# A change to a kernel

A Trainium2 kernel in raw Bass. Each change is traced through the code before it is run; then its result is given, and at the end why.

## The inputs

From the reference program:

~~~python
kernel_name = 'mk_early_fusion_d2_tok_img512_r4_e7622a'
~~~

The reference program's inputs, by name, type and shape:

~~~text
x: float32 [16, 3, 96, 96]
txt: float32 [16, 512, 128]
L0_tok_w: float32 [128, 768]
L0_tok_b: float32 [128]
L0_attn_W1: float32 [128, 640]
L0_attn_b1: float32 [640]
L0_attn_W2: float32 [256, 128]
L0_attn_b2: float32 [128]
L0_attn_gamma: float32 [2, 128]
L0_attn_beta: float32 [2, 128]
L0_attn_norm_scale: float32 []
L0_ffn_W_router: float32 [128, 32]
L0_ffn_b_router: float32 [32]
L0_ffn_W_up: float32 [8, 128, 341]
L0_ffn_b_up: float32 [8, 341]
L0_ffn_W_down: float32 [32, 341, 128]
L0_ffn_b_down: float32 [32, 128]
L1_attn_Wqkv: float32 [384, 128]
L1_attn_gamma: float32 [384]
L1_attn_beta: float32 [384]
L1_attn_Wproj: float32 [128, 128]
L1_attn_bproj: float32 [128]
L1_ffn_ln_scale: float32 [128]
L1_ffn_ln_bias: float32 [128]
L1_ffn_shared_in_w: float32 [512, 128]
L1_ffn_shared_out_w: float32 [128, 256]
L1_ffn_shared_out_b: float32 [128]
L1_ffn_expert_in_w: float32 [512, 128]
L1_ffn_expert_out_weight: float32 [8, 128, 256]
L1_ffn_expert_out_bias: float32 [8, 128]
L1_ffn_group_gate_w: float32 [2, 128]
L1_ffn_expert_gate_w: float32 [8, 128]
L1_ffn_group_bias: float32 [2]
L1_ffn_expert_bias: float32 [8]
~~~

## The kernel

This version passes the check below. Parts that the changes do not touch are left out, as marked.

~~~python
import concourse.bass as bass
from concourse import mybir
from contextlib import ExitStack
import numpy as np
F32 = mybir.dt.float32
BF16 = mybir.dt.bfloat16
I32 = mybir.dt.int32
F32R = mybir.dt.float32r
ALU = mybir.AluOpType
ACT = mybir.ActivationFunctionType
AX = mybir.AxisListType
B = 16
P = 128
TEXT = 512
PATCHES = 36
S = TEXT + PATCHES
NT = B * S
HALF = S // 2
# ... lines 19 to 22 left out
NGRP = 4
SEG = NT // NGRP
SEGP = -(-SEG // 32) * 32
TOPK = NT // NE
BLK = 8
CUTS = 2
# ... lines 29 to 43 left out
TILES = -(-NT // CH) * CT
CHUNKS = TILES // CT
NTP = TILES * P
# ... lines 47 to 51 left out
    at = 0
# ... lines 53 to 60 left out
LN_TOTALS = {"centred": lambda n: 8 * NGRP, "evacuated": lambda n: 8 * NGRP, "squared": lambda n: 2 * NGRP,
             "var": lambda n: NGRP, "std": lambda n: NGRP * n, "rstd": lambda n: 3 * NGRP * n,
             "bc": lambda n: 4 * NGRP * n, "scaled": lambda n: 4 * NGRP * n, "joined": lambda n: 4 * NGRP * (n - 1), "eps": lambda n: n}
# ... lines 64 to 67 left out
def layernorm(nc, k, H, XN, variants, tag, gain=None):
    sets = NGRP
    with ExitStack() as st:
        sb = lambda n, s, d: st.enter_context(nc.sbuf_tensor(f"{tag}_{n}", s, d))
        ps = lambda n, s: st.enter_context(nc.psum_tensor(f"{tag}_{n}", s, F32))
        nv = len(variants)
        sq = [sb(f"square{g}", [P, S], F32) for g in range(NGRP)]
        rstd = [sb(f"rstd{v}", [P, HALF], F32) for v in range(nv)]
        rstd_parts = [[[sb(f"rstd{v}{part}{i}", [P, HALF], F32R) for part in range(2)] for v in range(nv)] for i in range(2)]
        eps = [sb(f"eps{v}", [P, 1], F32) for v in range(nv)]
        xc_ps = [ps(f"centred{j}", [P, 512]) for j in range(3)]
        var_ps = ps("var", [P, 512])
        bc_ps = [ps(f"bcast{j}", [P, 2, 512]) for j in range(2)]
        centred, evacuated, squared, var_done, std_done, rstd_done, bc_done, scaled, joined, eps_set = (
            k["ln_sems"][n][0] for n in LN_TOTALS)
        (centred0, evacuated0, squared0, var0, std0, rstd0, bc0, scaled0, joined0, eps0) = (k["ln_sems"][n][1] for n in LN_TOTALS)
        for n, total in LN_TOTALS.items():
            k["ln_sems"][n][1] += total(nv)
        for_h = [sb(f"for_h{g}", [P, S], F32) for g in range(NGRP)] if nv == 2 else None
        block = st.enter_context(nc.Block())
        def tokens(t, i, g, j):
            at = (g * NGRP + i) * S + j * HALF
            return t[:, at:at + HALF]
        def whole(t, i, g):
            at = (g * NGRP + i) * S
            return t[:, at:at + S]
        @block.tensor
        def _(pe):
            def center(i, n):
                c = 8 * i + n
                if c >= 3:
                    pe.wait_ge(evacuated, evacuated0 + c - 2)
                nc.tensor.matmul(xc_ps[c % 3][:, 0:HALF], k["center"][:], tokens(H, i, n // 2, n % 2),
                                 start=True, stop=True).then_inc(centred, 1)
# ... lines 102 to 110 left out
                        last = nc.tensor.matmul(var_ps[32 * g:32 * g + 32, 0:HALF], k["mean_rows"][:, j, :],
                                                sq[g][:, j * HALF:(j + 1) * HALF], start=j == 0, stop=j == 1)
# ... lines 113 to 122 left out
                        last = nc.tensor.matmul(bc_ps[m % 2][:, j, 0:HALF], k["pick_wide"][:, g, j, :],
                                                rstd_parts[i % 2][v][part][:], start=part == 0, stop=part == 1)
# ... lines 125 to 155 left out
            def square(i, g):
                pool.wait_ge(evacuated, evacuated0 + 8 * i + 2 * g + 2)
                if i > 0:
                    pool.wait_ge(var_done, var0 + i)
                nc.gpsimd.tensor_tensor(sq[g][:], whole(XN, i, g), whole(XN, i, g), ALU.mult).then_inc(squared, 1)
# ... lines 161 to 214 left out
        sem = lambda n: nc.alloc_semaphore(f"in_{n}")
# ... lines 216 to 221 left out
        img_in, text_in, const_in, embedded, evacuated, bias_in, cut, laid = (
            sem(n) for n in ("image", "text", "const", "embedded", "evacuated", "bias", "cut", "laid"))
        half = B * PATCHES // 2
        Hb = H[:, 0:NT].rearrange("p (b s) -> p b s", b=B)
        block = st.enter_context(nc.Block())
# ... lines 227 to 248 left out
        def _(act):
            for name, src in consts:
                act.dma_start(k[name][:], x[src]).then_inc(const_in, 16)
            act.wait_ge(const_in, 16 * len(consts))
            at, _ = COLS["tok_b"]
            for j in range(2):
                act.wait_ge(embedded, j + 1)
                nc.scalar.activation(Hb[:, 8 * j:8 * j + 8, 0:PATCHES],
                                     emb[j][:, 0:half].rearrange("p (b s) -> p b s", b=8),
                                     ACT.Identity, bias=k["cols"][:, at:at + 1]).then_inc(evacuated, 1)
        @block.tensor
        def _(pe):
            pe.wait_ge(img_in, 32)
            for j in range(2):
                for t in range(TOK_K):
                    last = nc.tensor.matmul(emb[j][:, 0:half], tok_w[:, t, :], patches[:, t, j * half:(j + 1) * half],
                                            start=t == 0, stop=t == TOK_K - 1)
                last.then_inc(embedded, 1)
# ... lines 267 to 281 left out
                nc.vector.tensor_scalar(k["pick_wide"][:, g], k["pick_row"][:], 0.0, None, ALU.mult).then_inc(cut, 1)
            dve.wait_ge(cut, 6 + NGRP)
            for g in range(NGRP):
                nc.vector.tensor_copy(k["pick_wide"][32 * g:32 * g + 32, g], k["pick_row"][32 * g:32 * g + 32])
    nc.clear_and_free_semaphores([img_in, text_in, const_in, embedded, evacuated, bias_in, cut, laid])
def gated_attention(nc, k, x, H, HN, moe_d):
    used = []
    with ExitStack() as st:
        sb = lambda n, s, d=F32: st.enter_context(nc.sbuf_tensor(f"ga_{n}", s, d))
        ps = lambda n, s: st.enter_context(nc.psum_tensor(f"ga_{n}", s, F32))
        sem = lambda n: used.append(nc.alloc_semaphore(f"ga_{n}")) or used[-1]
        cos = sb("cos", [P, 3, S])
        sin = sb("sin", [P, 3, 2, S])
        GAP = 32
# ... lines 296 to 321 left out
        met, hs_low, qk_low, w_cut = sem("met"), sem("hs_low"), sem("qk_low"), sem("w_cut")
# ... lines 323 to 340 left out
        block = st.enter_context(nc.Block())
# ... lines 342 to 666 left out
        sb = lambda n, s, d=F32: st.enter_context(nc.sbuf_tensor(n, s, d))
# ... lines 668 to 684 left out
def router_norm(nc, k, H, XN, T, PR, keys, desc, half_expert):
    sets = NGRP
    NB32 = SEGP // 32
    first_block = [i * S // 32 for i in range(sets)] + [NB32]
    with ExitStack() as st:
        sb = lambda n, s, d=F32: st.enter_context(nc.sbuf_tensor(f"ln2_{n}", s, d))
        ps = lambda n, s: st.enter_context(nc.psum_tensor(f"ln2_{n}", s, F32))
# ... lines 692 to 695 left out
        sq = [sb(f"square{g}", [P, S]) for g in range(NGRP)]
        rstd = sb("rstd", [P, HALF])
        rstd_parts = [[sb(f"rstd{part}{i}", [P, HALF], F32R) for part in range(2)] for i in range(2)]
        eps = sb("eps", [P, 1])
        xc_ps = [ps(f"centred{j}", [P, 512]) for j in range(2)]
        var_ps = ps("var", [P, 512])
        bc_ps = [ps(f"bcast{j}", [P, 2, 512]) for j in range(2)]
# ... lines 703 to 705 left out
        block = st.enter_context(nc.Block())
        def tokens(t, i, g, j):
            at = (g * NGRP + i) * S + j * HALF
            return t[:, at:at + HALF]
        def whole(t, i, g):
            at = (g * NGRP + i) * S
            return t[:, at:at + S]
# ... lines 713 to 722 left out
        def _(pe):
            def center(i, n):
                c = 8 * i + n
                if c >= 2:
                    pe.wait_ge(evacuated, c - 1)
                nc.tensor.matmul(xc_ps[c % 2][:, 0:HALF], k["center"][:], tokens(H, i, n // 2, n % 2),
                                 start=True, stop=True).then_inc(centred, 1)
            def variance(i):
# ... lines 731 to 738 left out
                        last = nc.tensor.matmul(var_ps[32 * g:32 * g + 32, 0:HALF], k["mean_rows"][:, j, :],
                                                sq[g][:, j * HALF:(j + 1) * HALF], start=j == 0, stop=j == 1)
                last.then_inc(var_done, 1)
            def broadcast(i, g):
                m = 4 * i + g
                if g == 0:
                    pe.wait_ge(rstd_done, 3 * i + 3)
                if m >= 2:
                    pe.wait_ge(scaled, m - 1)
                for j in range(2):
                    for half in range(2):
                        last = nc.tensor.matmul(bc_ps[m % 2][:, j, 0:HALF], k["pick_wide"][:, g, j, :],
                                                rstd_parts[i % 2][half][:], start=half == 0, stop=half == 1)
                last.then_inc(bc_done, 1)
# ... lines 753 to 825 left out
        def _(pool):
            def square(i, g):
                pool.wait_ge(evacuated, 8 * i + 2 * g + 2)
                if i > 0:
                    pool.wait_ge(var_done, i)
                nc.gpsimd.tensor_tensor(sq[g][:], whole(XN, i, g), whole(XN, i, g), ALU.mult).then_inc(squared, 1)
# ... lines 832 to 850 left out
        def _(dve):
# ... lines 852 to 856 left out
            def invert(i):
                dve.wait_ge(std_done, i + 1)
                nc.vector.reciprocal(rstd[:], rstd[:]).then_inc(rstd_done, 1)
                dve.wait_ge(rstd_done, 3 * i + 1)
                part_high, part_low = rstd_parts[i % 2]
                nc.vector.tensor_copy(part_high[:], rstd[:]).then_inc(rstd_done, 1)
                dve.wait_ge(rstd_done, 3 * i + 2)
                nc.vector.tensor_tensor(part_low[:], rstd[:], part_high[:], ALU.subtract).then_inc(rstd_done, 1)
            def scale(i):
                for g in range(NGRP):
                    m = 4 * i + g
                    dve.wait_ge(bc_done, m + 1)
                    if g % 2 == 0:
                        dve.wait_ge(squared, 2 * i + g // 2 + 1)
                    nc.vector.tensor_tensor(
                        whole(XN, i, g).rearrange("p (a b) -> p a b", a=2),
                        whole(XN, i, g).rearrange("p (a b) -> p a b", a=2),
                        bc_ps[m % 2][:, :, 0:HALF], ALU.mult).then_inc(scaled, 1)
# ... lines 875 to 879 left out
            def total(i):
                dve.wait_ge(exps, i + 1)
                link(nc.vector.tensor_reduce(at(sm, i), blocks(i), AX.X, ALU.add))
                link(nc.vector.reciprocal(at(rs, i), at(sm, i)))
                dve.sem_inc(summed, 1)
# ... lines 885 to 916 left out
def choose_tokens(nc, k, x, XN, T, PR, keys, desc, half_expert, rows_d, slots_d, gather_idx, scatter_idx, used):
    with ExitStack() as st:
        sb = lambda n, s, d=F32: st.enter_context(nc.sbuf_tensor(f"ct_{n}", s, d))
        ps = lambda n, s: st.enter_context(nc.psum_tensor(f"ct_ps_{n}", s, F32))
        sem = lambda n: used.append(nc.alloc_semaphore(f"ct_s_{n}")) or used[-1]
# ... lines 922 to 944 left out
        high = sb("high", [P, CUTS, BLK])
# ... lines 946 to 968 left out
        SCALE = 2.0 ** 40
# ... lines 970 to 978 left out
        block = st.enter_context(nc.Block())
# ... lines 980 to 1113 left out
        def _(act):
# ... lines 1115 to 1120 left out
            for c in range(CUTS):
                last = nc.scalar.activation(above[:, c * WIDE:(c + 1) * WIDE], PR[:, c * WIDE:(c + 1) * WIDE], ACT.Sign, bias=neg_thr[:],
                                            scale=SCALE, accum_out=balance[:, c:c + 1])
# ... lines 1124 to 1132 left out
        def _(pe):
            def total(i, counted, summed):
                pe.wait_ge(counted, i + 1)
                nc.tensor.matmul(tot[:, 0:1], k["same_expert"][:], cnt[:], start=True, stop=True).then_inc(summed, 1)
# ... lines 1137 to 1166 left out
        def _(sp):
            whole = SEG // 32
# ... lines 1169 to 1199 left out
def run_experts(nc, k, x, gather_idx, scatter_idx, rows_d, y_d):
    with ExitStack() as st:
        sb = lambda n, s, d=F32: st.enter_context(nc.sbuf_tensor(f"ex_{n}", s, d))
        ps = lambda n, s: st.enter_context(nc.psum_tensor(f"ex_ps_{n}", s, F32))
        sem = lambda n: st.enter_context(nc.semaphore(f"ex_s_{n}"))
# ... lines 1205 to 1223 left out
        turned, xt_out, up_done, hid_done, down_done, tile_done, y_out, y_free, padded, shared = (
            sem(n) for n in ("turned", "xt_out", "up_done", "hid_done", "down_done", "tile_done", "y_out", "y_free", "padded", "shared"))
        sums = y_d.rearrange("c r d -> (c r) d")
        block = st.enter_context(nc.Block())
# ... lines 1228 to 1241 left out
        def _(pool):
            of = {t: e for e in range(NE) for t in fresh[e]}
            confirmed = [0]
            def gather(t):
                nc.gpsimd.indirect_dma_start(out=rows[t % NR][:], out_offset=None, in_=rows_d,
                                             in_offset=bass.IndirectOffsetOnAxis(ap=gather_idx[:, t:t + 1], axis=0)).then_inc(landed[of[t] % RING], 16)
            def confirm(until):
# ... lines 1249 to 1251 left out
                if n > 0:
                    pool.sem_inc(y_free, n)
# ... lines 1254 to 1269 left out
        def _(pe):
# ... lines 1271 to 1286 left out
            def project_down(e):
# ... lines 1288 to 1302 left out
                else:
                    pe.wait_ge(tile_done, last_tile[e] + 1)
                    pe.sem_inc(down_done, 1)
# ... lines 1306 to 1313 left out
        def _(act):
            at, _ = COLS["up_b"]
            act.wait_ge(padded, 1)
            for e in range(NE):
                act.wait_ge(turned, e + 1)
                n = len(fresh[e]) * P
                nc.scalar.activation(xt[:, fresh[e][0] * P:fresh[e][0] * P + n], xt_ps[e % 2][:, 0:n], ACT.Copy).then_inc(xt_out, 1)
                if e >= 2:
                    act.wait_ge(down_done, e - 1)
                for f, (_, m) in enumerate(FT):
                    act.wait_ge(up_done, 3 * e + f + 1)
                    bias = k["cols"][0:m, at + e // 4 * 3 + f:at + e // 4 * 3 + f + 1]
                    nc.scalar.activation(hid[e % 2][0:m, f, P:P + TOPK], up_ps[0:m, f, 0:TOPK], ACT.Silu, bias=bias).then_inc(hid_done, 1)
# ... lines 1327 to 1350 left out
def add_rows(nc, k, H, y_d):
    with ExitStack() as st:
        sem = lambda n: st.enter_context(nc.semaphore(f"ar_{n}"))
        NBUF = 4
        rows = [[st.enter_context(nc.sbuf_tensor(f"ar_rows{p}{q}", [P, 5, P], F32)) for q in range(2)] for p in range(NBUF)]
        out_ps = [st.enter_context(nc.psum_tensor(f"ar_ps{p}", [P, 2, 512], F32)) for p in range(NBUF)]
        turned, summed, joined = sem("turned"), sem("summed"), sem("joined")
        loaded = [sem(f"loaded{p}") for p in range(NBUF)]
        tail = S - 4 * P
        block = st.enter_context(nc.Block())
        @block.sync
        def _(sp):
            sp.sem_inc(turned, NBUF)
            with sp.Fori(0, B // NBUF) as i:
                for p in range(NBUF):
                    c = NBUF * i + p
                    sp.wait_ge(turned, c + 1)
                    for q in range(2):
                        at = c * S
                        sp.dma_start(rows[p][q][:, 0:4, :], y_d[q][bass.ds(at, 4 * P), :].rearrange("(t p) d -> p t d", p=P)).then_inc(loaded[p], 16)
                        sp.dma_start(rows[p][q][0:tail, 4, :], y_d[q][bass.ds(at + 4 * P, tail), :]).then_inc(loaded[p], 16)
        @block.gpsimd
        def _(pool):
            with pool.Fori(0, B // NBUF) as i:
                for p in range(NBUF):
                    pool.wait_ge(loaded[p], 64 * i + 64)
                    for n, t in ((P, slice(0, 4)), (tail, slice(4, 5))):
                        last = nc.gpsimd.tensor_tensor(rows[p][0][0:n, t], rows[p][0][0:n, t], rows[p][1][0:n, t], ALU.add)
                    last.then_inc(joined, 1)
        @block.tensor
        def _(pe):
            pe.sem_inc(summed, NBUF)
            with pe.Fori(0, B // NBUF) as i:
                for p in range(NBUF):
                    c = NBUF * i + p
                    pe.wait_ge(joined, c + 1)
                    pe.wait_ge(summed, c + 1)
                    for t in range(4):
                        nc.tensor.transpose(out_ps[p][:, 0, t * P:(t + 1) * P], rows[p][0][:, t, :], k["ident"][:])
                    nc.tensor.transpose(out_ps[p][:, 1, 0:tail], rows[p][0][0:tail, 4, :], k["ident"][0:tail, 0:tail]).then_inc(turned, 1)
        @block.vector
        def _(dve):
            with dve.Fori(0, B // NBUF) as i:
                for p in range(NBUF):
                    c = NBUF * i + p
                    dve.wait_ge(turned, NBUF + c + 1)
                    for at, n, bank in ((0, 4 * P, 0), (4 * P, tail, 1)):
                        hb = H[:, bass.ds(c * S + at, n)]
                        last = nc.vector.tensor_tensor(hb, hb, out_ps[p][:, bank, 0:n], ALU.add)
# ... lines 1400 to 1405 stand in the diff
        QKV = sb("qkv", [P, 3, NT])
# ... lines 1407 to 1450 stand in the diff
            act.sem_inc(kept, NQ)
            with act.Fori(0, B // NQ) as i:
# ... lines 1453 to 1459 stand in the diff
            act.wait_ge(stats_done, 1)
# ... lines 1461 to 1521 stand in the diff
        sem = lambda n: st.enter_context(nc.semaphore(f"at_s_{n}"))
        QA = 256
        QR = S - 2 * QA
        KT = 5
        STEPS = 2 * KT
        TAIL = S - 4 * P
        AGAIN = 64
        TWICE = AGAIN + TAIL
        LAST = STEPS - 1
        qs = sb("qs", [P, S], BF16)
        vs = sb("vs", [P, 4 * P + TWICE], BF16)
        vsum = [sb(f"vsum{m}", [P, 1]) for m in range(3)]
        ks = [sb(f"ks{m}", [P, S], BF16) for m in range(3)]
        qm = [sb(f"qm{m}", [P, HEADS, S], BF16) for m in range(3)]
        vv = [sb(f"vv{m}", [P, KT, 2 * P], BF16) for m in range(3)]
        spare = k["down_b3"][:, 0:8 * QA].rearrange("p (h g n) -> p h g n", h=2, g=2)
# ... lines 1538 to 1543 left out
        w3 = sb("w3", [P, 3, P], BF16)
# ... lines 1545 to 1548 left out
        slot = [st.enter_context(nc.psum_tensor(f"at_slot{n}", [P, 2, 512], F32)) for n in range(3)]
        out_ps = [st.enter_context(nc.psum_tensor(f"at_out{j}", [P, 512], F32)) for j in range(2)]
        (w_in, cut, q_rect, k_rect, v_rect, q_lift, k_lift, v_lift, q_spiked, q_ready, k_ready, v_ready, sum_ready, s_ps, by_dve, by_act,
         o_done, vt_ps, v_pos, v_neg, out_relu, out_lift, out_spiked, proj_ps, resid, ready, met, met_act, met_pe) = (sem(n) for n in (
            "w_in", "cut", "q_rect", "k_rect", "v_rect", "q_lift", "k_lift", "v_lift", "q_spiked", "q_ready", "k_ready", "v_ready", "sum_ready",
            "scores", "by_dve", "by_act", "o_done", "vt", "v_pos", "v_neg", "out_relu", "out_lift", "out_spiked", "proj", "resid", "ready",
            "met", "met_act", "met_pe"))
# ... lines 1556 to 1559 left out
        block = st.enter_context(nc.Block())
        def raw(c, b):
            return QKV[:, c, bass.ds(b * S, S)]
# ... lines 1563 to 1582 left out
        def _(sp):
            sp.dma_start(w, x["wproj"]).then_inc(w_in, 16)
            sp.dma_start(headmask[:], x["headmask"]).then_inc(w_in, 16)
        @block.tensor
        def _(pe):
            def score(b, m, T, half, first=False):
# ... lines 1589 to 1598 left out
                pe.sem_inc(met_pe, 1)
# ... lines 1600 to 1609 left out
            def weigh(b, m, T):
# ... lines 1611 to 1619 left out
                pe.sem_inc(met_pe, 1)
# ... lines 1621 to 1670 left out
        def _(act):
            def clip_high(b, m, T, first=False):
# ... lines 1673 to 1677 left out
                act.sem_inc(met_act, 1)
                if T < LAST:
                    r = TWICE if T == 4 else P
                    nc.scalar.activation(to[0:r], of[0:r], ACT.Relu, bias=four[0:r], scale=-1.0).then_inc(by_act, 1)
                else:
                    nc.scalar.activation(to[:, :, 0:2 * QR * KT], of[:, :, 0:2 * QR * KT], ACT.Relu, bias=four[:], scale=-1.0).then_inc(by_act, 1)
# ... lines 1684 to 1689 left out
            def rectify(b, c, done):
                nc.scalar.activation(raw(c, b), raw(c, b), ACT.Relu, bias=up_shift[:, c:c + 1], scale=up_scale[:, c:c + 1]).then_inc(done, 1)
            def out_rectify(b, m, j):
# ... lines 1693 to 1696 left out
                act.sem_inc(met_act, 1)
# ... lines 1698 to 1721 left out
        def lift(eng, dst, of, by):
            return eng.tensor_scalar(dst, of, by, MAGIC, ALU.mult, ALU.add)
# ... lines 1724 to 1819 left out
                nc.vector.scalar_tensor_tensor(hb, out_ps[j][:, 0:width(j)], k["cols"][:, at:at + 1], hb, ALU.add, ALU.add).then_inc(resid, 1)
# ... lines 1821 to 1866 left out
def last_ffn(nc, k, x, H, out):
    with ExitStack() as st:
        sb = lambda n, s, d=F32: st.enter_context(nc.sbuf_tensor(f"ff_{n}", s, d))
        F = sb("tokens", [P, NTP])
# ... lines 1871 to 1873 left out
        high = {n: sb(f"{n}_high", s, F32R) for n, s in shapes.items()}
        low = {n: sb(f"{n}_low", s, F32R) for n, s in shapes.items()}
        last_norm(nc, k, x, H, F, GL, high, low)
        mix_experts(nc, k, H, F, GL, high, low, out)
def last_norm(nc, k, x, H, F, GL, high, low):
    sets = NGRP
    a, eps_value = 1.0 + 1e-5, 1e-10
    groups = [(t, min(16, TILES - t)) for t in range(0, TILES, 16)]
    with ExitStack() as st:
        sb = lambda n, s, d=F32: st.enter_context(nc.sbuf_tensor(f"ln4_{n}", s, d))
        ps = lambda n, s: st.enter_context(nc.psum_tensor(f"ln4_{n}", s, F32))
        sem = lambda n: st.enter_context(nc.semaphore(f"ln4_s_{n}"))
        sq = [sb(f"square{g}", [P, S]) for g in range(NGRP)]
        rstd = sb("rstd", [P, HALF])
        rstd_parts = [[sb(f"rstd{part}{i}", [P, HALF], F32R) for part in range(2)] for i in range(2)]
        eps = sb("eps", [P, 1])
        gates = sb("gates", [P, 32])
        weights = {n: sb(n, list(t.shape)) for n, t in high.items()}
        xc_ps = [ps(f"centred{j}", [P, 512]) for j in range(2)]
        var_ps = ps("var", [P, 512])
        bc_ps = [ps(f"bcast{j}", [P, 2, 512]) for j in range(2)]
        logits_ps = [ps("logits_ps", [P, 512]), var_ps]
        centred, evacuated, squared, var_done, std_done, rstd_done, bc_done, scaled, eps_set = (
            sem(n) for n in ("centred", "evacuated", "squared", "var", "std", "rstd", "bc", "scaled", "eps"))
        gates_in, loaded, affine, gated, turned, split, padded = (sem(n) for n in ("gates_in", "loaded", "affine", "gated", "turned", "split", "padded"))
        block = st.enter_context(nc.Block())
        def tokens(t, i, g, j):
            at = (i * NGRP + g) * S + j * HALF
            return t[:, at:at + HALF]
        def whole(t, i, g):
            at = (i * NGRP + g) * S
            return t[:, at:at + S]
        @block.sync
        def _(sp):
            for name in weights:
                sp.dma_start(weights[name][:], x[name]).then_inc(loaded, 16)
            sp.wait_ge(padded, 1)
            sp.dma_start(gates[:, 0:10], x["gates"]).then_inc(gates_in, 16)
            sp.wait_ge(loaded, 16 * len(weights))
            sp.wait_ge(gates_in, 16)
        @block.tensor
        def _(pe):
            def center(i, n):
                c = 8 * i + n
                if c >= 2:
                    pe.wait_ge(evacuated, c - 1)
                nc.tensor.matmul(xc_ps[c % 2][:, 0:HALF], k["center"][:], tokens(H, i, n // 2, n % 2),
                                 start=True, stop=True).then_inc(centred, 1)
            def variance(i):
# ... lines 1923 to 1930 left out
                        last = nc.tensor.matmul(var_ps[32 * g:32 * g + 32, 0:HALF], k["mean_rows"][:, j, :],
                                                sq[g][:, j * HALF:(j + 1) * HALF], start=j == 0, stop=j == 1)
                last.then_inc(var_done, 1)
            def broadcast(i, g):
                m = 4 * i + g
                if g == 0:
                    pe.wait_ge(rstd_done, 3 * i + 3)
                if m >= 2:
                    pe.wait_ge(scaled, m - 1)
                for j in range(2):
                    for part in range(2):
                        last = nc.tensor.matmul(bc_ps[m % 2][:, j, 0:HALF], k["pick_wide"][:, g, j, :],
                                                rstd_parts[i % 2][part][:], start=part == 0, stop=part == 1)
                last.then_inc(bc_done, 1)
            def gate(n):
                t, count = groups[n]
# ... lines 1947 to 1978 left out
        def _(act):
            def bend(i, g):
                act.wait_ge(scaled, 4 * i + g + 1)
                at, bt = COLS["ln_scale"][0], COLS["ln_bias"][0]
                nc.scalar.activation(whole(F, i, g), whole(F, i, g), ACT.Identity, bias=k["cols"][:, bt:bt + 1],
                                     scale=k["cols"][:, at:at + 1]).then_inc(affine, 1)
# ... lines 1985 to 2006 left out
        def _(pool):
# ... lines 2008 to 2011 left out
            def square(i, g):
                pool.wait_ge(evacuated, 8 * i + 2 * g + 2)
                if i > 0:
                    pool.wait_ge(var_done, i)
                nc.gpsimd.tensor_tensor(sq[g][:], whole(F, i, g), whole(F, i, g), ALU.mult).then_inc(squared, 1)
# ... lines 2017 to 2033 left out
        def _(dve):
            def invert(i):
                dve.wait_ge(std_done, i + 1)
                nc.vector.reciprocal(rstd[:], rstd[:]).then_inc(rstd_done, 1)
                dve.wait_ge(rstd_done, 3 * i + 1)
                part_high, part_low = rstd_parts[i % 2]
                nc.vector.tensor_copy(part_high[:], rstd[:]).then_inc(rstd_done, 1)
                dve.wait_ge(rstd_done, 3 * i + 2)
                nc.vector.tensor_tensor(part_low[:], rstd[:], part_high[:], ALU.subtract).then_inc(rstd_done, 1)
            def scale(i):
                for g in range(NGRP):
                    m = 4 * i + g
                    dve.wait_ge(bc_done, m + 1)
                    if g % 2 == 0:
                        dve.wait_ge(squared, 2 * i + g // 2 + 1)
                    nc.vector.tensor_tensor(
                        whole(F, i, g).rearrange("p (a b) -> p a b", a=2),
                        whole(F, i, g).rearrange("p (a b) -> p a b", a=2),
                        bc_ps[m % 2][:, :, 0:HALF], ALU.mult).then_inc(scaled, 1)
            def turn(n):
                t, count = groups[n]
# ... lines 2055 to 2067 left out
def mix_experts(nc, k, H, F, GL, high, low, out):
    with ExitStack() as st:
        sb = lambda n, s, d=F32: st.enter_context(nc.sbuf_tensor(f"mx_{n}", s, d))
        sem = lambda n: st.enter_context(nc.semaphore(f"mx_s_{n}"))
# ... lines 2072 to 2074 left out
        es, tmp, pr, sel = (sb(n, [P, TILES, 4]) for n in ("chosen", "tmp", "probs", "sel"))
        beats = sb("beats", [P, TILES, 6])
        step, shifted, exps, counted = (sem(n) for n in ("step", "shifted", "exps", "counted"))
# ... lines 2078 to 2090 left out
        high_done, low_done, f_high, f_low, stored, met = (sem(n) for n in ("high", "low", "f_high", "f_low", "stored", "met"))
# ... lines 2092 to 2108 left out
        def _(sp):
            with sp.Fori(0, CHUNKS - 1) as c:
                sp.wait_ge(added, 2 * c + 3)
                sp.sem_inc(met, 1)
                sp.dma_start(out[:, bass.ds(c * CH, CH)], H[:, bass.ds(c * CH, CH)]).then_inc(stored, 16)
            sp.wait_ge(added, 2 * (CHUNKS - 1) + 3)
            sp.dma_start(out[:, (CHUNKS - 1) * CH:NT], H[:, (CHUNKS - 1) * CH:NT]).then_inc(stored, 16)
            sp.wait_ge(stored, 16 * CHUNKS)
        @block.tensor
        def _(pe):
            def project(c, p, s):
# ... lines 2120 to 2125 left out
                for ps, at in ((a_ps, 0), (b_ps, 2)):
                    for f in range(2):
                        cols = slice((at + f) * P, (at + f + 1) * P)
# ... lines 2129 to 2131 left out
            def experts(c, p, t):
                if t == 0:
                    pe.wait_ge(low_done, 2 * c + 1)
                tokens = slice(t * P, (t + 1) * P)
                for a in range(2):
                    pe.wait_ge(weighed, 6 * c + 2 * t + a + 1)
                    for f in range(2):
                        cols = slice(a * 512, (a + 1) * 512)
# ... lines 2140 to 2172 left out
            pe.sem_inc(cnt_ps, 1)
# ... lines 2174 to 2178 left out
        def _(act):
            def swish(c, s):
                act.wait_ge(projected, 2 * c + 1 + (s == "S"))
                nc.scalar.activation(silu[s][:], a_ps[:, :, 0:CH], ACT.Silu).then_inc(silu_done, 1)
            def body(c, p, first, final):
# ... lines 2184 to 2186 left out
                nc.scalar.activation(cnt_t[:], r_ps[0:NEX + 1, 0:CH], ACT.Copy).then_inc(cnt_out, 1)
# ... lines 2188 to 2195 left out
        def _(pool):
            def keep(c):
                pool.wait_ge(cnt_ps, c + 1)
                nc.gpsimd.tensor_copy(cnt_b[:], cnt[:, bass.ds(c * CT, CT), :]).then_inc(cnt_kept, 1)
            def f_low_part(c, p):
                pool.wait_ge(f_high, c + 1)
                nc.gpsimd.tensor_tensor(f_parts[p][1][:], F[:, bass.ds(c * CH, CH)], f_parts[p][0][:], ALU.subtract).then_inc(f_low, 1)
            def hid_low_part(c, p, s):
                pool.wait_ge(high_done, 2 * c + 1 + (s == "S"))
                nc.gpsimd.tensor_tensor(h[s][p][1][:], hid[s][:], h[s][p][0][:], ALU.subtract).then_inc(low_done, 1)
# ... lines 2206 to 2217 left out
            pool.wait_ge(counted, 3)
            loop(pool, body)
        @block.vector
        def _(dve):
            def f_high_part(c, p):
                if not (isinstance(c, int) and c < 2):
                    dve.wait_ge(projected, 2 * c - 2)
                nc.vector.tensor_copy(f_parts[p][0][:], F[:, bass.ds(c * CH, CH)]).then_inc(f_high, 1)
# ... lines 2226 to 2260 left out
            def route():
# ... lines 2262 to 2269 left out
                nc.vector.tensor_tensor(tmp[:], GL[:, :, 6:10], wide(s, 4), ALU.mult)
                link(nc.vector.tensor_tensor(es[:], GL[:, :, 2:6], wide(ns, 4), ALU.mult))
                link(nc.vector.tensor_tensor(es[:], es[:], tmp[:], ALU.add))
                link(nc.vector.tensor_reduce(mx[:], es[:], AX.X, ALU.max))
                nc.vector.tensor_tensor(es[:], es[:], wide(mx, 4), ALU.subtract).then_inc(shifted, 1)
                dve.wait_ge(exps, 1)
                link(nc.vector.tensor_reduce(tot[:], es[:], AX.X, ALU.add))
                link(nc.vector.reciprocal(tot[:], tot[:]))
# ... lines 2278 to 2286 left out
                nc.vector.tensor_tensor(sel[:, :, 1], won[0], won[3], ALU.subtract)
                link(nc.vector.tensor_tensor(sel[:, :, 0], won[0], won[1], ALU.add))
                nc.vector.tensor_tensor(sel[:, :, 3], sel[:, :, 3], won[5], ALU.add)
                nc.vector.tensor_tensor(sel[:, :, 2], sel[:, :, 2], won[5], ALU.subtract)
                nc.vector.tensor_tensor(sel[:, :, 1], sel[:, :, 1], won[4], ALU.subtract)
# ... lines 2292 to 2299 left out
                link(nc.vector.reciprocal(tot[:], tot[:]))
# ... lines 2301 to 2304 left out
                nc.vector.tensor_tensor(cnt[:, :, 0:4], sel[:], wide(ns, 4), ALU.mult).then_inc(counted, 1)
                nc.vector.tensor_tensor(cnt[:, :, 4:8], sel[:], wide(s, 4), ALU.mult).then_inc(counted, 1)
                nc.vector.memset(cnt[:, :, 8:9], 1.0).then_inc(counted, 1)
            dve.sem_inc(weighed, 2)
            dve.sem_inc(added, 1)
            f_high_part(0, 0)
            f_high_part(1, 1)
            route()
            loop(dve, body)
            add(CHUNKS - 1)
def build(nc, x, out):
    with ExitStack() as ctx:
        sb = lambda n, s, d=F32: ctx.enter_context(nc.sbuf_tensor(n, s, d))
        H = sb("H", [P, NTP])
        k = {"center": sb("center_sb", [P, P]), "mean_rows": sb("mean_rows_sb", [P, 2, 32]), "pick_row": sb("pick_row_sb", [P, 2, P]),
             "pick_wide": sb("pick_wide", [P, NGRP, 2, P], F32R),
             "cols": sb("cols_sb", [P, NCOLS]), "ident": sb("ident_sb", [P, P]), "ones_bf": sb("ones_bf", [P, P], BF16), "b1_v3": sb("b1_v3", [P, EXPAND], BF16),
             "down_b3": sb("down_b3", [P, NE * P], BF16),
             "same_expert": sb("same_expert_sb", [P, P]), "earlier_group": sb("earlier_group_sb", [P, P]),
# ... lines 2324 to 2329 stand in the diff
                 nc.dram_tensor("expert_slots", [PLANES * LIST_ROWS, BLK], I32, kind="Internal").ap())
        with ExitStack() as st:
            k["W1"] = st.enter_context(nc.sbuf_tensor("W1_sb", [P, 5 * P], F32))
            k["W2"] = st.enter_context(nc.sbuf_tensor("W2_sb", [P, 2, P], F32))
            load_inputs(nc, x, k, H)
            HN = st.enter_context(nc.sbuf_tensor("HN", [P, NT], F32))
            layernorm(nc, k, H, HN, [(1.0, 1e-5), (1.0 + 1e-6, 1e-11)], "ln1",
                      gain=k["cols"][:, COLS["norm"][0]:COLS["norm"][0] + 1])
            gated_attention(nc, k, x, H, HN, moe_d)
        moe_first(nc, k, x, H, moe_d)
        spiking_attention(nc, k, x, H)
        last_ffn(nc, k, x, H, out)
def _arrays(inp):
    f = np.float32
    a = {}
    img = np.asarray(inp["x"]).reshape(B, 3, 6, 16, 6, 16).transpose(1, 3, 5, 0, 2, 4)
# ... lines 2346 to 2356 left out
    parts = {
# ... lines 2358 to 2361 left out
        "router_b": np.tile(np.asarray(inp["L0_ffn_b_router"]), NGRP)[:, None],
# ... lines 2363 to 2367 left out
    a["cols"] = np.concatenate([parts[n] for n in COLS], axis=1)
    a["wqkv"] = np.asarray(inp["L1_attn_Wqkv"]).T
# ... lines 2370 to 2381 left out
    a["center"] = (np.eye(P) - 1.0 / P).astype(f)
    a["mean_rows"] = np.broadcast_to((np.arange(32)[None] // 16 == np.arange(2)[:, None]) / P, (P, 2, 32)).astype(f)
# ... lines 2384 to 2422 left out
~~~

## The check

Each version is built for the chip and then run in the instruction-level simulator with its race detector on. The run must end, and the outputs must be finite and agree with the reference within bounds. A version can fail by a data race, a semaphore race, a deadlock, NaN or inf, wrong values, a read of memory that it has not written, or a refusal by the build. The simulator fills memory that was never written with NaN and refuses most reads of bytes that still belong to an earlier tile. The race detector takes semaphore waits and drains, with what follows from them, as order. Queue order serves between TensorE's matmuls and transposes, except in the row-tile case below; on another engine it does not order a compute instruction's write after an earlier compute instruction's read, whatever the distance. It also counts as data races, when nothing orders them, two engines on one PSUM bank and 32-partition quadrant, reads included; two matmuls from different row tiles of one tiling mode into one bank and quadrant; and two Pool instructions in which different Q7 cores both read or both write the same 16 partitions, the cores being counted from each operand's start partition. A wait on an engine's compute instruction covers its earlier compute instructions. Most reads of SBUF or PSUM bytes last written under another tensor's name are refused, padding included.

## Change 1, to the kernel above

~~~diff
--- before.py
+++ after.py
@@ -1400,6 +1400,153 @@
                     last.then_inc(summed, 1)
 MAGIC = float(1 << 23)
 UPWARD = 1.0 + 2.0 ** -23
+def spike_norm(nc, k, x, H, XN, spikes, w3):
+    sets, nv, tag, LAG = NGRP, 1, "ln3", 3
+    with ExitStack() as st:
+        sb = lambda n, s, d: st.enter_context(nc.sbuf_tensor(f"{tag}_{n}", s, d))
+        ps = lambda n, s: st.enter_context(nc.psum_tensor(f"{tag}_{n}", s, F32))
+        sq = [sb(f"square{g}", [P, S], F32) for g in range(NGRP)]
+        rstd = sb("rstd", [P, HALF], F32)
+        rstd_parts = [[sb(f"rstd{part}{i}", [P, HALF], F32R) for part in range(2)] for i in range(2)]
+        eps = sb("eps", [P, 1], F32)
+        w = sb("w", [P, 3 * P], F32)
+        xc_ps = [ps(f"centred{j}", [P, 512]) for j in range(3)]
+        var_ps = ps("var", [P, 512])
+        bc_ps = [ps(f"bcast{j}", [P, 2, 512]) for j in range(2)]
+        centred, evacuated, squared, var_done, std_done, rstd_done, bc_done, scaled, joined, eps_set = (
+            k["ln_sems"][n][0] for n in LN_TOTALS)
+        (centred0, evacuated0, squared0, var0, std0, rstd0, bc0, scaled0, joined0, eps0) = (k["ln_sems"][n][1] for n in LN_TOTALS)
+        for n, total in LN_TOTALS.items():
+            k["ln_sems"][n][1] += total(nv)
+        w_in, cut, lifted = k["ln3_sems"]
+        block = st.enter_context(nc.Block())
+        def tokens(t, i, g, j):
+            at = (g * NGRP + i) * S + j * HALF
+            return t[:, at:at + HALF]
+        def whole(t, i, g):
+            at = (g * NGRP + i) * S
+            return t[:, at:at + S]
+        @block.sync
+        def _(sp):
+            sp.dma_start(w[:], x["wqkv"]).then_inc(w_in, 16)
+        @block.tensor
+        def _(pe):
+            def center(i, n):
+                c = 8 * i + n
+                if c >= 3:
+                    pe.wait_ge(evacuated, evacuated0 + c - 2)
+                nc.tensor.matmul(xc_ps[c % 3][:, 0:HALF], k["center"][:], tokens(H, i, n // 2, n % 2),
+                                 start=True, stop=True).then_inc(centred, 1)
+            def variance(i):
+                for g in range(NGRP):
+                    if g % 2 == 0:
+                        pe.wait_ge(squared, squared0 + 2 * i + g // 2 + 1)
+                    else:
+                        pe.wait_ge(evacuated, evacuated0 + 8 * i + 2 * g + 2)
+                    if g == 0 and i > 0:
+                        pe.wait_ge(std_done, std0 + nv * i)
+                    for j in range(2):
+                        last = nc.tensor.matmul(var_ps[32 * g:32 * g + 32, 0:HALF], k["mean_rows"][:, j, :],
+                                                sq[g][:, j * HALF:(j + 1) * HALF], start=j == 0, stop=j == 1)
+                last.then_inc(var_done, 1)
+            def broadcast(i, vg):
+                g = vg
+                m = 4 * i + g
+                if g == 0:
+                    pe.wait_ge(rstd_done, rstd0 + 3 * i + 3)
+                if m >= 2:
+                    pe.wait_ge(scaled, scaled0 + m - 1)
+                for j in range(2):
+                    for part in range(2):
+                        last = nc.tensor.matmul(bc_ps[m % 2][:, j, 0:HALF], k["pick_wide"][:, g, j, :],
+                                                rstd_parts[i % 2][part][:], start=part == 0, stop=part == 1)
+                last.then_inc(bc_done, 1)
+            for n in range(8):
+                center(0, n)
+            variance(0)
+            for t in range(sets + 1):
+                for n in range(8):
+                    if t + 1 < sets:
+                        center(t + 1, n)
+                    if t >= 1 and (n + 1) * nv % 2 == 0:
+                        broadcast(t - 1, (n + 1) * nv // 2 - 1)
+                if t + 1 < sets:
+                    variance(t + 1)
+        @block.scalar
+        def _(act):
+            act.wait_ge(eps_set, eps0 + nv)
+            for i in range(sets):
+                for n in range(8):
+                    g, j = divmod(n, 2)
+                    c = 8 * i + n
+                    act.wait_ge(centred, centred0 + c + 1)
+                    last = nc.scalar.activation(tokens(XN, i, g, j), xc_ps[c % 3][:, 0:HALF], ACT.Copy)
+                    if g % 2 == 1:
+                        last = nc.scalar.activation(sq[g][:, j * HALF:(j + 1) * HALF], xc_ps[c % 3][:, 0:HALF], ACT.Square)
+                    last.then_inc(evacuated, 1)
+                act.wait_ge(var_done, var0 + i + 1)
+                if i > 0:
+                    act.wait_ge(rstd_done, rstd0 + 3 * nv * i)
+                nc.scalar.activation(rstd[:], var_ps[:, 0:HALF], ACT.Sqrt, bias=eps[:], scale=1.0).then_inc(std_done, 1)
+        @block.gpsimd
+        def _(pool):
+            def square(i, g):
+                pool.wait_ge(evacuated, evacuated0 + 8 * i + 2 * g + 2)
+                if i > 0:
+                    pool.wait_ge(var_done, var0 + i)
+                nc.gpsimd.tensor_tensor(sq[g][:], whole(XN, i, g), whole(XN, i, g), ALU.mult).then_inc(squared, 1)
+            def lift(i, g):
+                pool.wait_ge(scaled, scaled0 + 4 * i + g + 1)
+                nc.gpsimd.tensor_scalar(whole(XN, i, g), whole(XN, i, g), UPWARD, MAGIC, ALU.mult, ALU.add).then_inc(lifted, 1)
+            square(0, 0)
+            square(0, 2)
+            for t in range(sets + 1):
+                for g in (0, 2):
+                    if t + 1 < sets:
+                        square(t + 1, g)
+                    if t >= 1:
+                        lift(t - 1, g)
+                        lift(t - 1, g + 1)
+        @block.vector
+        def _(dve):
+            def invert(i):
+                dve.wait_ge(std_done, std0 + i + 1)
+                n = rstd0 + 3 * i
+                nc.vector.reciprocal(rstd[:], rstd[:]).then_inc(rstd_done, 1)
+                dve.wait_ge(rstd_done, n + 1)
+                high, low = rstd_parts[i % 2]
+                nc.vector.tensor_copy(high[:], rstd[:]).then_inc(rstd_done, 1)
+                dve.wait_ge(rstd_done, n + 2)
+                nc.vector.tensor_tensor(low[:], rstd[:], high[:], ALU.subtract).then_inc(rstd_done, 1)
+            def scale(i, g):
+                m = 4 * i + g
+                dve.wait_ge(bc_done, bc0 + m + 1)
+                if g % 2 == 0:
+                    dve.wait_ge(squared, squared0 + 2 * i + g // 2 + 1)
+                dst = whole(XN, i, g).rearrange("p (a b) -> p a b", a=2)
+                nc.vector.scalar_tensor_tensor(dst, dst, 0.0, bc_ps[m % 2][:, :, 0:HALF], ALU.max, ALU.mult).then_inc(scaled, 1)
+            def land(n):
+                i, g = divmod(n, NGRP)
+                dve.wait_ge(lifted, n + 1)
+                nc.vector.tensor_scalar(whole(spikes, i, g), whole(XN, i, g), MAGIC, 4.0, ALU.subtract, ALU.min)
+            nc.vector.memset(eps[:], 1e-5).then_inc(eps_set, 1)
+            dve.wait_ge(w_in, 16)
+            for part in range(3):
+                nc.vector.tensor_copy(w3[:, part, :], w[:]).then_inc(cut, 1)
+                dve.wait_ge(cut, 2 * part + 1)
+                nc.vector.tensor_tensor(w[:], w[:], w3[:, part, :], ALU.subtract).then_inc(cut, 1)
+                dve.wait_ge(cut, 2 * part + 2)
+            invert(0)
+            for t in range(1, sets + 1):
+                if t < sets:
+                    invert(t)
+                for g in range(NGRP):
+                    n = NGRP * (t - 1) + g
+                    scale(t - 1, g)
+                    if n >= LAG:
+                        land(n - LAG)
+            for n in range(B - LAG, B):
+                land(n)
 def spiking_attention(nc, k, x, H):
     with ExitStack() as st:
         sb = lambda n, s, d=F32: st.enter_context(nc.sbuf_tensor(f"sa_{n}", s, d))
@@ -1407,44 +1554,36 @@
         scale = sb("scale", [P, 3])
         shift = sb("shift", [P, 3])
         with ExitStack() as lnst:
-            XN = lnst.enter_context(nc.sbuf_tensor("XN3", [P, NT], F32))
-            layernorm(nc, k, H, XN, [(1.0, 1e-5)], "ln3")
-            project_qkv(nc, k, x, XN, QKV, scale, shift)
+            spikes = lnst.enter_context(nc.sbuf_tensor("spikes", [P, NT], BF16))
+            w3 = lnst.enter_context(nc.sbuf_tensor("w3", [P, 3, 3 * P], BF16))
+            spike_norm(nc, k, x, H, QKV[:, 0, :], spikes, w3)
+            project_qkv(nc, k, spikes, w3, QKV, scale, shift)
         attend(nc, k, x, H, QKV, scale, shift)
-def project_qkv(nc, k, x, XN, QKV, scale, shift):
+def project_qkv(nc, k, spikes, w3, QKV, scale, shift):
     with ExitStack() as st:
         sb = lambda n, s, d=F32: st.enter_context(nc.sbuf_tensor(f"pq_{n}", s, d))
         sem = lambda n: st.enter_context(nc.semaphore(f"pq_s_{n}"))
-        w = sb("w", [P, 3 * P])
-        w3 = sb("w3", [P, 3, 3 * P], BF16)
-        spikes = [sb(f"spikes{p}", [P, S], BF16) for p in range(2)]
         stats = sb("stats", [P, 3, 2 * B, 6])
         mv = sb("mv", [P, 3, 2])
         eps = sb("eps", [P, 1])
         tmp = sb("tmp", [P, 3])
         NQ = 4
         q_ps = [st.enter_context(nc.psum_tensor(f"pq_ps{n}", [P, 2, 512], F32)) for n in range(NQ)]
-        w_in, cut, clipped, spiked, projected, kept, counted, met, stats_done, std_done = (
-            sem(n) for n in ("w_in", "cut", "clipped", "spiked", "projected", "kept", "counted", "met", "stats", "std"))
+        projected, kept, counted, met, normed, stats_done, std_done = (
+            sem(n) for n in ("projected", "kept", "counted", "met", "normed", "stats", "std"))
         block = st.enter_context(nc.Block())
-        @block.sync
-        def _(sp):
-            sp.dma_start(w[:], x["wqkv"]).then_inc(w_in, 16)
         @block.tensor
         def _(pe):
-            pe.sem_inc(projected, 1)
-            pe.wait_ge(cut, 7)
             with pe.Fori(0, B // NQ) as i:
                 for m in range(NQ):
-                    c = NQ * i + m
-                    pe.wait_ge(spiked, 2 * c + 2)
                     for t in range(3):
-                        n = 3 * c + t
+                        n = 3 * (NQ * i + m) + t
                         pe.wait_ge(kept, n + 1)
+                        pe.sem_inc(met, 1)
                         for j in range(2):
                             for part in range(3):
                                 last = nc.tensor.matmul(q_ps[(3 * m + t) % NQ][:, j, 0:HALF], w3[:, part, t * P:(t + 1) * P],
-                                                        spikes[m % 2][:, j * HALF:(j + 1) * HALF], start=part == 0, stop=part == 2)
+                                                        spikes[:, bass.ds((NQ * i + m) * S + j * HALF, HALF)], start=part == 0, stop=part == 2)
                         last.then_inc(projected, 1)
         @block.scalar
         def _(act):
@@ -1453,7 +1592,7 @@
                 for m in range(NQ):
                     for t in range(3):
                         n = 3 * (NQ * i + m) + t
-                        act.wait_ge(projected, n + 2)
+                        act.wait_ge(projected, n + 1)
                         act.sem_inc(met, 1)
                         nc.scalar.activation(QKV[:, t, bass.ds((NQ * i + m) * S, S)].rearrange("p (a b) -> p a b", a=2),
                                              q_ps[(3 * m + t) % NQ][:, :, 0:HALF], ACT.Copy).then_inc(kept, 1)
@@ -1461,61 +1600,31 @@
             nc.scalar.activation(tmp[:], mv[:, :, 1], ACT.Sqrt, bias=eps[:], scale=1.0).then_inc(std_done, 1)
         @block.vector
         def _(dve):
-            dve.wait_ge(w_in, 16)
-            for part in range(3):
-                nc.vector.tensor_copy(w3[:, part, :], w[:]).then_inc(cut, 1)
-                dve.wait_ge(cut, 2 * part + 1)
-                nc.vector.tensor_tensor(w[:], w[:], w3[:, part, :], ALU.subtract).then_inc(cut, 1)
-                dve.wait_ge(cut, 2 * part + 2)
-            nc.vector.memset(eps[:], 1e-5).then_inc(cut, 1)
-            def spike(c, p):
-                xb = XN[:, bass.ds(c * S, S)]
-                nc.vector.tensor_scalar(xb, xb, 4.0, 0.0, ALU.min, ALU.max).then_inc(clipped, 1)
-                dve.wait_ge(clipped, c + 1)
-                dve.wait_ge(projected, 3 * c - 2)
-                dve.sem_inc(met, 1)
-                nc.vector.tensor_scalar(xb, xb, UPWARD, MAGIC, ALU.mult, ALU.add).then_inc(spiked, 1)
-                dve.wait_ge(spiked, 2 * c + 1)
-                nc.vector.tensor_scalar(spikes[p][:], xb, MAGIC, None, ALU.subtract).then_inc(spiked, 1)
-            def count(c, m):
-                for t in range(3):
-                    n = 3 * c + t
-                    dve.wait_ge(kept, NQ + n + 1)
-                    dve.sem_inc(met, 1)
-                    for j in range(2):
-                        last = nc.vector.bn_stats(stats[:, t, bass.ds(2 * c + j, 1), :].rearrange("p a b -> p (a b)"),
-                                                  QKV[:, t, bass.ds(c * S + j * HALF, HALF)])
-                    last.then_inc(counted, 1)
-            def first_spike(c, p):
-                xb = XN[:, c * S:(c + 1) * S]
-                nc.vector.tensor_scalar(xb, xb, 4.0, 0.0, ALU.min, ALU.max).then_inc(clipped, 1)
-                dve.wait_ge(clipped, c + 1)
-                nc.vector.tensor_scalar(xb, xb, UPWARD, MAGIC, ALU.mult, ALU.add).then_inc(spiked, 1)
-                dve.wait_ge(spiked, 2 * c + 1)
-                nc.vector.tensor_scalar(spikes[p][:], xb, MAGIC, None, ALU.subtract).then_inc(spiked, 1)
-            first_spike(0, 0)
-            with dve.Fori(0, B // NQ - 1) as i:
+            nc.vector.memset(eps[:], 1e-5)
+            with dve.Fori(0, B // NQ) as i:
                 for m in range(NQ):
-                    spike(NQ * i + m + 1, (m + 1) % 2)
-                    count(NQ * i + m, m)
-            for m in range(NQ):
-                c = B - NQ + m
-                if c + 1 < B:
-                    spike(c + 1, (m + 1) % 2)
-                count(c, m)
+                    c = NQ * i + m
+                    for t in range(3):
+                        n = 3 * c + t
+                        dve.wait_ge(kept, NQ + n + 1)
+                        dve.sem_inc(met, 1)
+                        for j in range(2):
+                            last = nc.vector.bn_stats(stats[:, t, bass.ds(2 * c + j, 1), :].rearrange("p a b -> p (a b)"),
+                                                      QKV[:, t, bass.ds(c * S + j * HALF, HALF)])
+                        last.then_inc(counted, 1)
             dve.wait_ge(counted, 3 * B)
             for t in range(3):
                 last = nc.vector.bn_aggr(mv[:, t, :], stats[:, t].rearrange("p a b -> p (a b)"))
             last.then_inc(stats_done, 1)
             dve.wait_ge(std_done, 1)
             g0, b0 = COLS["bn_gamma"][0], COLS["bn_beta"][0]
-            nc.vector.reciprocal(tmp[:], tmp[:]).then_inc(cut, 1)
-            dve.wait_ge(cut, 8)
-            nc.vector.tensor_tensor(scale[:], tmp[:], k["cols"][:, g0:g0 + 3], ALU.mult).then_inc(cut, 1)
-            dve.wait_ge(cut, 9)
-            nc.vector.tensor_tensor(tmp[:], mv[:, :, 0], scale[:], ALU.mult).then_inc(cut, 1)
-            dve.wait_ge(cut, 10)
-            nc.vector.tensor_tensor(shift[:], k["cols"][:, b0:b0 + 3], tmp[:], ALU.subtract).then_inc(cut, 1)
+            nc.vector.reciprocal(tmp[:], tmp[:]).then_inc(normed, 1)
+            dve.wait_ge(normed, 1)
+            nc.vector.tensor_tensor(scale[:], tmp[:], k["cols"][:, g0:g0 + 3], ALU.mult).then_inc(normed, 1)
+            dve.wait_ge(normed, 2)
+            nc.vector.tensor_tensor(tmp[:], mv[:, :, 0], scale[:], ALU.mult).then_inc(normed, 1)
+            dve.wait_ge(normed, 3)
+            nc.vector.tensor_tensor(shift[:], k["cols"][:, b0:b0 + 3], tmp[:], ALU.subtract).then_inc(normed, 1)
 def attend(nc, k, x, H, QKV, scale, shift):
     with ExitStack() as st:
         sb = lambda n, s, d=F32: st.enter_context(nc.sbuf_tensor(f"at_{n}", s, d))
@@ -2324,6 +2433,7 @@
              "router": sb("router_sb", [P, NE]), "group_row": sb("group_row_sb", [P, 4]), "lanes": sb("lanes_sb", [P, BLK]),
              "owner": sb("owner_sb", [P, 2, NE - 1]), "odd": sb("odd_sb", [P, TILES])}
         k["ln2_sems"] = {n: ctx.enter_context(nc.semaphore(f"ln2_{n}")) for n in LN2_SEMS}
+        k["ln3_sems"] = [ctx.enter_context(nc.semaphore(f"ln3_{n}")) for n in ("w_in", "cut", "lifted")]
         k["ln_sems"] = {n: [ctx.enter_context(nc.semaphore(f"ln_{n}")), 0] for n in LN_TOTALS}
         moe_d = (nc.dram_tensor("token_rows", [NROWS, ROWW], F32, kind="Internal").ap(),
                  nc.dram_tensor("moe_sums", [2, NROWS, P], F32, kind="Internal").ap(),
~~~

### Trace

1. Inventory.
 - Hunk 1 adds `spike_norm`: tensors `ln3_*`, PSUM 3 + 1 + 2×2 banks, the `ln_sems` counters with their bases, `ln3_sems` (`w_in`, `cut`, `lifted`), output `spikes` (bf16), weights `w3`, scratch `XN = QKV[:, 0, :]`.
 - Hunk 2 replaces XN3, `layernorm` and the old `project_qkv`: PE reads `spikes` by register offset, `projected` loses its initial increment, and `met` gains PE.
 - Hunk 3 changes the ACT wait from `n + 2` to `n + 1`.
 - Hunk 4 has DVE only do bn_stats in one loop; `normed` replaces `cut`.
 - Hunk 5 allocates `ln3_sems`.

2. Space. PSUM in `spike_norm` is 3+1+4 = 8 banks, and in `project_qkv` 4×2 = 8. In SBUF, XN3 at 8768×4 = 35072 bytes gives way to `spikes` at 17536 plus `w3` at 2304, so the norm phase shrinks even with `w` at 1536. The names `w3` and `spikes` do not clash with `at_w3`. Three long-lived semaphores are added and several scoped ones removed, which in what is printed stays under the 256 on the core, of which some are reserved.

3. Counters. `evacuated` rises 8 per i, 32 in all; `squared` 2 per i, 8; `var` 4; `std` 4; `rstd` 3 per i, 12; `bc` and `scaled` 16; `eps` 1; `joined` 0. These equal `LN_TOTALS` with n = 1. The bases are read before the update, so waits start from the ln1 totals. `lifted`, `cut` and `w_in` start at 0 and are used once.

4. Can the pool order deadlock? Pool runs square(0,0), (0,2), (1,0), (1,2). At t=1 it runs square(2,0), lift(0,0), lift(0,1), square(2,2), lift(0,2), lift(0,3).
 - square(2,0) needs evacuated 18 and var_done 2. PE issues variance(1) before t=1, and center(2,0) and center(2,1) before broadcast(0,0).
 - lift(0,0) needs scaled 1, so bc_done 1. That is broadcast(0,0) at n=1, with rstd_done 3 from invert(0).
 - DVE reaches scale(0,0) after invert(1), which needs std_done 2. ACT gives it after var_done 2 and rstd_done 3.
 - square(2,2) needs evacuated 22, center(2,5). Before that PE has only broadcast(0,0) and (0,1), which need no scale. broadcast(0,2) then needs scaled 1.
 - variance(2) needs squared 5 and 6, available once scaled reaches 2. No cycle appears.

5. Middle and last trips on DVE. At t=1, scale(0,0) to (0,3) are followed by land(0), needing lifted 1. At t=2, invert(2) needs std_done 3, satisfied by variance(2). Then come land(1) to land(4); land(4) needs lifted 5, lift(1,0), behind square(3,0) with evacuated 26, center(3,1). At t=3, invert(3) needs squared 8, and square(3,2) sits behind lift(1,1), which needs scaled 6, given at t=2. At t=4, land(9) to (12) run, and the tail does land(13) to (15), needing lifted 16. Pool's t=4 supplies lift(3,3). Pool lifts run in order 4(t−1)+g, matching `lifted, n + 1`.

6. Are buffers reused safely?
 - `xc_ps[c % 3]`: center c waits for evacuation c−3, and the increment sits on the last ACT reader.
 - `sq` even: Pool waits var_done i. `sq` odd: ACT waited for var_done of the preceding set before going on.
 - `var_ps`: PE waits std_done i.
 - `rstd`: ACT waits rstd_done 3i, past the low subtraction.
 - `rstd_parts[0]`: invert(2) follows scale(0,3), which waited for bc_done 4, so every broadcast(0,·) has read it.
 - `bc_ps[m % 2]`: broadcast m waits scaled m−1.
 These are completion waits.

7. Is XN shared safely by its accesses? ACT writes a block; Pool squares it if g is even; DVE scales it after bc_done, which follows variance's evacuated 8i+8, and after `squared` for even g. Pool lifts it after scaled 4i+g+1. DVE lands it after lifted n+1. No later write to that block occurs inside this Block. All Pool operands start at partition 0, so each core keeps its own 16 partitions and nothing crosses.

8. Operand legality. `scalar_tensor_tensor` has one PSUM input (`bc_ps`) and one SBUF input; the PSUM page of the Trainium skill allows VectorE at most one from PSUM. `lift` on GpSimd touches SBUF only. Argument order agrees with the printed attention use: out, in0, scalar, in1, ops.

9. Are values preserved? Old: clip to [0,4], times UPWARD, plus 2^23, minus 2^23. New: max(xc,0)·rstd, then the same rounding, then minus MAGIC and min 4. rstd is positive, so the relu commutes. Rounding is monotone and 4·UPWARD rounds to 4, so min after rounding gives the same integer. The results 0 to 4 are exact in bf16. Epsilon 1e-5 and scale 1.0 match the former variant. Blocks at (g·4+i)·S cover all 16 batches.

10. Weight split. DVE sets eps first, which frees ACT, then waits `w_in` 16. Copy and subtraction alternate with cut 1 to 6, so each read and in-place write of `w` is separated. PE reads `w3` only in the next Block.

11. Does the Block boundary order `spikes`? The last land carries no increment. In the passing code PE does not wait for `const_in` in `load_inputs`, yet the next Block's first `center` matmul reads `k["center"]` without a wait, so Block exit supplies order in code that meets the same detector. The same boundary separates land's reads of QKV plane 0 from ACT's new writes.

12. `project_qkv` first trips. ACT adds 4 to `kept`. PE n=0 needs 1; n=4 needs 5, activation 0 done; slot (3m+t)%4 equals n%4. `projected` after n is n+1, matching ACT's new wait. n=47 needs kept 48, met by activation 43. The removed `spiked` and `cut` waits guarded tensors now finished in the prior Block.

13. Does `met` with three incrementers race? No printed line waits on it in this function, so no wait can be met by differing increments. The register-offset matmul operand starts at (4i+m)·548 + 274j bf16 elements; the last ends at 8768, inside `spikes`, and is element aligned.

14. DVE statistics. c covers 0 to 15, and `kept, NQ + n + 1` means activation n finished; the last needs 52 = 4 + 48. counted reaches 48 before bn_aggr. The eps memset lost its own increment, but ACT's sqrt waits `stats_done`, an increment on a later DVE instruction, which covers it. normed 1, 2, 3 separate the reads and rewrites of `tmp`, `scale` and `shift`; `attend` is the next Block.

15. Weighing: no fault was found. The riskiest new access is Pool's in-place lift on QKV plane 0 between DVE's scale and land, closed by `pool.wait_ge(scaled, scaled0 + 4 * i + g + 1)` and `dve.wait_ge(lifted, n + 1)`. What remains is the builder's treatment of a register-offset matmul operand, where nothing printed forbids it. The forecast is a pass.

Verdict before the run: it passes the check (chance of passing: 87 in 100).

### Result

The version passed the check.

## Why change 1 passed

A near version failed with a semaphore race:

~~~text
SemaphoreRace: SP (I-5968) increments semaphore 129:ln3_w_in from 0 to 16 but is not ordered after Pool (I-5964), which cleared it: on hardware the increment may land before that and be discarded.
~~~

From that version to this one:

~~~diff
--- before.py
+++ after.py
@@ -1419,5 +1419,5 @@
         for n, total in LN_TOTALS.items():
             k["ln_sems"][n][1] += total(nv)
-        w_in, cut, lifted = (st.enter_context(nc.semaphore(f"ln3_{n}")) for n in ("w_in", "cut", "lifted"))
+        w_in, cut, lifted = k["ln3_sems"]
         block = st.enter_context(nc.Block())
         def tokens(t, i, g, j):
@@ -2434,4 +2434,5 @@
              "owner": sb("owner_sb", [P, 2, NE - 1]), "odd": sb("odd_sb", [P, TILES])}
         k["ln2_sems"] = {n: ctx.enter_context(nc.semaphore(f"ln2_{n}")) for n in LN2_SEMS}
+        k["ln3_sems"] = [ctx.enter_context(nc.semaphore(f"ln3_{n}")) for n in ("w_in", "cut", "lifted")]
         k["ln_sems"] = {n: [ctx.enter_context(nc.semaphore(f"ln_{n}")), 0] for n in LN_TOTALS}
         moe_d = (nc.dram_tensor("token_rows", [NROWS, ROWW], F32, kind="Internal").ap(),
~~~

The place easiest to break is SP's first instruction, `sp.dma_start(w[:], x["wqkv"]).then_inc(w_in, 16)`, which waits for nothing. It is safe here because `k["ln3_sems"]` is made in `build` beside `k["ln2_sems"]`, long before, and `spike_norm` only picks it up with `w_in, cut, lifted = k["ln3_sems"]`.

The near version differs only in entering `nc.semaphore(f"ln3_{n}")` inside `spike_norm`. Its message names the pair: SP I-5968 raises `ln3_w_in` from 0 to 16, unordered after Pool I-5964, which cleared it, so the increment may be discarded. The rule comes from the message: an increment that comes after the clear of its semaphore must be ordered after that clear. Where that clear originates is not printed; likely it is a `nc.clear_and_free_semaphores` call just before `spike_norm`, like the one at the end of `load_inputs`.

The earlier kernel had the same unguarded load in `project_qkv`, with a scoped `w_in`; likely the `layernorm` Block, which takes its semaphores from `k["ln_sems"]`, stood between the clear and the load. In this version `spike_norm` stands there for the scoped semaphores of `project_qkv`, and its own are not released at its end.

The data accesses also hold: `lift` waits for `scaled`, `land` for `lifted`.

On a chip. No chip run of this version is shown, and a pass in the simulator leaves that open.

The trace in hindsight. The forecast was right. Steps 4 to 7 and 12 to 14 decided it, since they follow each semaphore count to the wait that uses it; recounted, 16 lifts, 48 `counted` and `kept` 52 all agree. The risk shown by the near run was missed: step 3 says `lifted`, `cut` and `w_in` "start at 0" without asking what clears them or whether SP's load follows that clear. Step 11 rested on an inference from passing code that the Block boundary orders `land`'s unincremented writes; the run accepts that order in the checker. The doubt in step 15 over a register-offset matmul operand is settled for build and simulator only.

To carry over. When a change gives a new phase its own semaphores and starts it with an unguarded DMA, find where those semaphores are allocated and cleared, and check that the first increment is ordered after the clear.
